# A change to a kernel

A Trainium2 kernel in raw Bass. Each change is traced through the code before it is run; then its result is given, and at the end why.

## The inputs

From the reference program:

~~~python
kernel_name = 'mk_hybrid_d1_jaxref_r8_58bbe9'
~~~

The reference program's inputs, by name, type and shape:

~~~text
L0_attn_a_x: float32 [16, 256, 128]
L0_attn_a_wq: float32 [16, 64, 128]
L0_attn_a_wk: float32 [16, 64, 128]
L0_attn_a_wv: float32 [16, 64, 128]
L0_attn_a_wo: float32 [128, 1024]
L0_attn_b_Wq: float32 [128, 128]
L0_attn_b_Wk: float32 [128, 128]
L0_attn_b_Wv: float32 [128, 128]
L0_attn_b_Wo: float32 [128, 128]
L0_attn_b_bo: float32 [128]
L0_ffn_slot_init: float32 [64, 128]
L0_ffn_w1: float32 [256, 64]
L0_ffn_b1: float32 [64]
L0_ffn_w2: float32 [64, 64]
L0_ffn_b2: float32 [64]
L0_ffn_tau: float32 [1]
L0_ffn_Wih: float32 [384, 128]
L0_ffn_Whh: float32 [384, 128]
L0_ffn_bih: float32 [384]
L0_ffn_bhh: float32 [384]
L0_ffn_wq: float32 [128, 32]
L0_ffn_bq: float32 [32]
L0_ffn_wk: float32 [128, 32]
L0_ffn_bk: float32 [32]
L0_ffn_wv: float32 [128, 128]
L0_ffn_bv: float32 [128]
L0_ffn_ln_g: float32 [128]
L0_ffn_ln_b: float32 [128]
L0_ffn_wvp: float32 [128, 128]
L0_ffn_bvp: float32 [128]
L0_ffn_wo: float32 [128, 128]
L0_ffn_bo: float32 [128]
~~~

## The kernel

This version passes the check below. Parts that the changes do not touch are left out, as marked.

~~~python
import concourse.bass as bass
from concourse import mybir
from contextlib import ExitStack
import numpy as np
F32 = mybir.dt.float32
F16 = mybir.dt.float16
BF16 = mybir.dt.bfloat16
ACT = mybir.ActivationFunctionType
ALU = mybir.AluOpType
X_AXIS = mybir.AxisListType.X
NB, SEQ, D = 16, 256, 128
NT = NB * SEQ // 128
QT = SEQ // 128
H = 16
EA = 64
EB = D // H
GA = H // 4
NS, TOPK, DQ, DH = 64, 8, D // 4, D // 2
EPS = 1e-5
V_UP = 32.0
CHUNKS = 2
CB = NB // CHUNKS
CT = CB * QT
PAIRS = CB // 2
MASKED = -1e30
TAKEN = -3e38
W = EA + 1
ROLLS = H // 2
HV = 9
TB = 8
class Chain:
    def __init__(self, eng, sem):
        self.eng, self.sem, self.count, self.looped = eng, sem, 0, 0
    def link(self, ins):
        self.count += 1
        ins.then_inc(self.sem, 1)
        self.eng.wait_ge(self.sem, self.looped + self.count)
    def enter(self, trip, per):
        self.looped, self.before, self.per = trip * per, self.count, per
    def leave(self, trips):
        assert self.count - self.before == self.per, (self.count - self.before, self.per)
        self.looped, self.count = 0, self.before + trips * self.per
def a_steps(first=False, last=False):
    steps = []
    for g in range(GA):
        prepare = not (last and g == GA - 1)
        def put(cond, *new):
            steps.extend((kind, g, n) for kind, n in new if cond)
        put(True, ("later", 0), ("exps", 0))
        put(prepare, ("qk", 0), ("masks", 0), ("qk", 1))
        put(prepare, ("lo", 0))
        put(True, ("later", 1), ("exps", 1))
        put(prepare, ("max", 0), ("v", 0), ("lo", 1))
        put(True, ("pv", 0))
        put(prepare, ("masks", 1), ("max", 1))
        put(g == 1 and not first, ("project", 0))
        put(not (first and g == 0), ("turn", 0))
        put(g == 2 and not last, ("apply", 0))
        put(True, ("pv", 1))
        put(g == 2 and not last, ("xt", 0))
        put(prepare, ("maxrow", 0))
        put(True, ("normal", 0))
        put(g == 1 and not last, ("norm", 0))
        put(last and g == 2, ("ffn_stats", 0))
        put(last and g == 3, ("ffn_apply", 0))
    return steps
def b_steps(par, former=True, before=True, ahead=True, ahead2=True):
    one, two = ahead, ahead2
    steps = []
    def put(cond, *names):
        if cond:
            steps.extend((n[0], par, n[1]) if isinstance(n, tuple) else (n, par, 0) for n in names)
    put(True, "soft")
    put(one, "v", ("roll", 0), ("roll", 1))
    put(before, "project")
    put(former, ("gather", 1))
    put(one, ("roll", 2))
    put(before, ("projects", 1))
    put(former, "normal")
    put(one, ("roll", 3))
    put(True, "sumexp")
# ... lines 82 to 85 left out
    put(before, ("projects", 3))
    put(one, ("dots", 0), ("roll", 5))
    put(before, "add")
    put(two, "norm")
    put(True, ("weigh", 2))
    put(one, ("roll", 6), ("flip", 0))
    put(two, "apply")
    put(one, ("roll", 7))
    put(two, "xt")
    put(one, ("dots", 1))
    put(True, ("gather", 0))
    put(two, "qk")
    put(one, ("flip", 1))
    return steps
A_PROLOGUE = [("norm", 3, 0), ("apply", 3, 0), ("xt", 3, 0), ("qk", 3, 0), ("masks", 3, 0), ("qk", 3, 1), ("lo", 3, 0),
              ("max", 3, 0), ("v", 3, 0), ("lo", 3, 1), ("masks", 3, 1), ("max", 3, 1), ("maxrow", 3, 0)]
A_EPILOGUE = [("turn", 0, 0), ("project", 0, 0)]
B_PROLOGUE = [("norm", 0, 0), ("apply", 0, 0), ("xt", 0, 0), ("qk", 0, 0), ("v", 1, 0)]
for m in range(ROLLS):
    B_PROLOGUE += [("roll", 1, m)] + ([("dots", 1, m // 4)] if m % 4 == 3 else [])
B_PROLOGUE += [("flip", 1, 0), ("flip", 1, 1), ("norm", 1, 0), ("apply", 1, 0), ("xt", 1, 0), ("qk", 1, 0)]
B_EPILOGUE = ([("project", 0, 0)] + [("projects", 0, m) for m in range(1, 4)] +
              [("gather", 0, 1), ("normal", 0, 0), ("ffn_stats", 0, 0), ("add", 0, 0), ("expand", 0, 0),
               ("ffn_apply", 0, 0), ("project", 1, 0)] + [("projects", 1, m) for m in range(1, 4)] + [("add", 1, 0)])
R_STEPS = ("qk", "v", "turn", "project", "xt", "maxrow")
def fills_of(steps):
    return [s for s in steps if s[0] in R_STEPS]
A_PLAN = [(A_PROLOGUE, -1, None), (a_steps(first=True), 0, None), (a_steps(), 1, NB - 2),
          (a_steps(last=True), NB - 1, None), (A_EPILOGUE, NB, None)]
B_PLAN = [(B_PROLOGUE, -1, None), (b_steps(0, former=False, before=False) + b_steps(1, before=False), 0, None),
          (b_steps(0) + b_steps(1), 1, NB // 2 - 2),
          (b_steps(0, ahead2=False) + b_steps(1, ahead=False, ahead2=False), NB // 2 - 1, None),
          (B_EPILOGUE, NB // 2, None)]
F_PLAN = [("stats", 1), ("hidden", 0), ("apply", 1), ("logits", 0), ("hidden", 1),
          ("logits", 1), ("top", 0), ("alpha", 0), ("read", 0), ("top", 1), ("slots", 0), ("inputs", 0), ("alpha", 1),
          ("read", 1), ("gates", 0), ("slots", 1), ("inputs", 1)]
LATER = ["gates", "candidate", "new", "qkv", "scores", "probs", "attend", "ynorm", "values", "out"]
# ... lines 123 to 125 left out
class Fill:
    def __init__(self, number, looped, former):
        self.bank, self.count, self.former = number % 2, number + 1 + looped, former
def run_plan(eng, plan, do, chain=None, per=0):
    number, history = 0, []
    for steps, index, trips in plan:
        mine = fills_of(steps)
        if trips:
            assert len(mine) % 2 == 0 and [f[0] for f in history[-2:]] == mine[-2:]
            with eng.Fori(0, trips) as i:
                if chain:
                    chain.enter(i, per)
                past, k = [(f, index - 1 + i) for f in mine[-2:]], 0
                for step in steps:
                    fill = None
                    if step[0] in R_STEPS:
                        fill = Fill(number + k, i * len(mine), past[-2])
                        past.append((step, index + i))
                        k += 1
                    do(step, index + i, fill)
            if chain:
                chain.leave(trips)
            history += [(f, index + trips - 1) for f in mine]
            number += trips * len(mine)
        else:
            for step in steps:
                fill = None
                if step[0] in R_STEPS:
                    fill = Fill(number, 0, history[-2] if len(history) >= 2 else None)
                    history.append((step, index))
                    number += 1
                do(step, index, fill)
PACK_NAMES = {
    "first": ["ident", "a_wqk", "a_wv"],
    "masks": ["identb", "mask_q", "mask_k", "onehot"],
    "rest": ["a_wo", "w2b", "tau", "w1a", "w1b", "b1", "slot", "slot_t", "wih_t", "whh_t", "bih", "bhh", "wq", "bq",
             "wk", "bk", "wv", "bv", "ln_g", "ln_b", "wvp", "wvp_t", "bvp", "wo", "bo", "heads", "rowmask", "b_wqkv",
# ... lines 163 to 165 left out
def build(nc, x_in, w_in, shapes, out):
    ctx = ExitStack()
    with ctx:
        def sb(name, shape, dt=F32, stage=ctx):
            return stage.enter_context(nc.sbuf_tensor(name, shape, dt))
        def sem(name):
            return ctx.enter_context(nc.semaphore(name))
        packs = {n: sb("w_" + n, list(p.shape), p.dtype) for n, p in w_in.items()}
        w = {}
        for pack, tile in packs.items():
            column = 0
            for name in PACK_NAMES[pack]:
                shape = shapes[name]
                size = int(np.prod(shape[1:]))
                flat = tile[0:shape[0], column:column + size]
                w[name] = flat if len(shape) == 2 else flat.rearrange(
# ... lines 182 to 185 left out
        ones = sb("ones", [128, 128])
        a_wqk_h, a_wqk_l = sb("a_wqk_h", [128, 8, 2, 128], F16), sb("a_wqk_l", [128, 8, 2, 128], F16)
        a_wv_h, a_wv_l = sb("a_wv_h", [128, H * EA], F16), sb("a_wv_l", [128, H * EA], F16)
        b_w_h, b_w_l = sb("b_w_h", [128, 3, 128], F16), sb("b_w_l", [128, 3, 128], F16)
        w2s = sb("w2s", [NS + 1, NS])
        inv_tau = sb("inv_tau", [NS + 1, 2])
        slot_mean, c1 = sb("slot_mean", [128, 1]), sb("c1", [DH, 1])
        brz = sb("brz", [128, 2])
        gate_h, hn_half = sb("gate_h", [128, 2, NS]), sb("hn_half", [128, NS])
        cmid, wcomb, crow = sb("cmid", [128, 1]), sb("wcomb", [128, 128]), sb("crow", [1, 128])
        minus_half, eps = sb("minus_half", [128, CT]), sb("eps", [128, CT])
        X = sb("X", [128, NT, D])
        stats, mv = sb("stats", [128, NT, 6]), sb("mv", [128, NT, 2])
        veps, rstd = sb("veps", [128, NT]), sb("rstd", [128, NT])
        xn = sb("xn", [128, QT, D])
        gate = sb("gate", [128, 1])
        xh, xl = sb("xh", [128, SEQ], F16), sb("xl", [128, SEQ], F16)
        a_vh, a_vl = sb("a_vh", [128, 2, QT, 4, W], F16), sb("a_vl", [128, 2, QT, 4, EA], F16)
        f_h = sb("f_h", [DH + 1, CT * 128])
        f_xs = [sb(f"f_xs{c}", [128, CT, D + 1]) for c in range(CHUNKS)]
        f_p = [sb(f"f_p{c}", [128, PAIRS, 2 * NS]) for c in range(CHUNKS)]
        with ExitStack() as in_f:
            f_xt = sb("f_xt", [128, CT * 128], stage=in_f)
            f_v8 = sb("f_v8", [128, CT, TOPK], stage=in_f)
            f_z, f_e = sb("f_z", [128, CT, NS], stage=in_f), sb("f_e", [128, CT, NS], stage=in_f)
            f_sum = sb("f_sum", [128, CT], stage=in_f)
            CHUNK_BUFFERS = {
                "al": [128, CT, NS],
                "alt": [128, CT // 2, 128], "den": [128, PAIRS], "si": [128, PAIRS, D], "sit": [128, 512],
                "r": [128, 512], "zg": [128, 512], "n": [128, 512], "t": [128, 512],
                "sn": [128, 512],
                "q": [DQ, 512], "k": [DQ, 512], "v": [128, PAIRS, D], "m": [128, PAIRS], "rs": [128, PAIRS],
                "s": [128, PAIRS, NS], "pt": [128, 512], "y": [128, PAIRS, D], "yt": [128, 512],
# ... lines 219 to 221 left out
        with ExitStack() as in_a:
            a_qk_h = sb("a_qk_h", [128, 2, 2, 2, SEQ], F16, stage=in_a)
            a_qk_l = sb("a_qk_l", [128, 2, 2, 2, SEQ], F16, stage=in_a)
            a_nm = sb("a_nm", [128, 2, QT, 128], BF16, stage=in_a)
            a_nmt = sb("a_nmt", [128, 2, SEQ], BF16, stage=in_a)
            a_p0 = sb("a_p0", [128, 2, 2, 2, SEQ], stage=in_a)
            a_p1 = sb("a_p1", [128, 2, 2, 2, 128], stage=in_a)
            a_ph0, a_pl0 = (sb("a_p%s0" % n, [128, 2, 2, 2, SEQ], F16, stage=in_a) for n in "hl")
            a_ph1, a_pl1 = (sb("a_p%s1" % n, [128, 2, 2, 2, 128], F16, stage=in_a) for n in "hl")
            a_rs = sb("a_rs", [128, QT, 4], stage=in_a)
            a_o = sb("a_o", [128, 2, QT, 4, EA], stage=in_a)
            a_ot = sb("a_ot", [128, 8, SEQ], stage=in_a)
        b_qt = sb("b_qt", [128, 2, SEQ])
        b_kh, b_kl = sb("b_kh", [128, 2, SEQ], F16), sb("b_kl", [128, 2, SEQ], F16)
        b_prod = sb("b_prod", [128, ROLLS, 2, SEQ])
        b_st = sb("b_st", [128, 2, 2 * SEQ])
# ... lines 238 to 244 left out
        banks = ctx.enter_context(nc.psum_tensor("PS", [128, 8, 512], F32))
        PS = [banks[:, i, :] for i in range(8)]
        R, T, M, O = PS[0:2], PS[2:4], PS[4:6], PS[6:8]
        TT, MM, OO = banks[:, 2:4, :], banks[:, 4:6, :], banks[:, 6:8, :]
        RB16 = [r[:, :].bitcast(BF16) for r in R]
        x_early, x_late, a_loaded, w_loaded = sem("x_early"), sem("x_late"), sem("a_loaded"), sem("w_loaded")
# ... lines 251 to 253 left out
        set_mm, set_ev, consts_set = sem("set_mm"), sem("set_ev"), sem("consts_set")
        def mm3(pe, dst, ah, al, bh, bl, start, stop):
            pe.matmul(dst, ah, bh, start=start, stop=False, skip_group_check=True)
            pe.matmul(dst, ah, bl, start=False, stop=False, skip_group_check=True)
            return pe.matmul(dst, al, bh, start=False, stop=stop, skip_group_check=True)
        def wait(eng, semaphore, value):
            if not (isinstance(value, int) and value <= 0):
                eng.wait_ge(semaphore, value)
        def one_tile(t):
            return slice(t, t + 1) if isinstance(t, int) else bass.ds(t, 1)
        def norm_stats(dve, link, X, tile, n, o=0):
            for t in range(n):
                ins = dve.bn_stats(stats[:, o + t, :], X[:, one_tile(tile + t), :].rearrange("p a d -> p (a d)"))
            link(ins)
            dve.memset(gate[:, :], 0.0)
            for t in range(n):
                ins = dve.bn_aggr(mv[:, o + t, :], stats[:, o + t, :])
            return ins
        def norm_rstd(pool, link, n, o=0):
            link(pool.tensor_tensor(veps[:, o:o + n], mv[:, o:o + n, 1], eps[:, 0:n], ALU.add))
            return pool.tensor_tensor(rstd[:, o:o + n], veps[:, o:o + n], minus_half[:, 0:n], ALU.pow)
        def norm_apply(dve, X, tile, n, dst, o=0):
            for t in range(n):
                ins = dve.tensor_scalar(dst[:, t, 0:D], X[:, one_tile(tile + t), :].rearrange("p a d -> p (a d)"),
                                        mv[:, o + t, 0:1], rstd[:, o + t:o + t + 1], ALU.subtract, ALU.mult)
            return ins
        f = {n: sem("f_" + n) for n in (
# ... lines 281 to 284 left out
        def early_norm(dve, link, kind, rep):
            k = rep * CHUNKS + 1
            if kind == "ffn_stats":
                norm_stats(dve, link, X, 0, CT, CT).then_inc(f["stats"], 1)
            else:
                dve.wait_ge(f["rstd"], k)
                norm_apply(dve, X, 0, CT, f_xs[0], CT).then_inc(f["normed"], 1)
        def early_rstd(pool, link, rep):
            pool.wait_ge(f["stats"], rep * CHUNKS + 1)
            norm_rstd(pool, link, CT, CT).then_inc(f["rstd"], 1)
        a_filled = sem("a_filled")
        a_stats, a_rstd, a_normed = sem("a_stats"), sem("a_rstd"), sem("a_normed")
        a_xh, a_xl = sem("a_xh"), sem("a_xl")
        a_hi, a_lo, a_values, a_maxrow = sem("a_hi"), sem("a_lo"), sem("a_values"), sem("a_maxrow")
        a_max_mm, a_maxed = sem("a_max_mm"), sem("a_maxed")
        a_exp_mm, a_exped, a_split, a_vhi = sem("a_exp_mm"), sem("a_exped"), sem("a_split"), sem("a_vhi")
        a_pv, a_normal, a_turned, a_added = sem("a_pv"), sem("a_normal"), sem("a_turned"), sem("a_added")
        def a_read(step, b):
            kind, g, j = step
            u = GA * b + g
            return {"qk": (a_lo, 2 * (u + 1) + j + 1), "v": (a_values, u + 2), "maxrow": (a_maxrow, u + 2),
                    "turn": (a_turned, u), "project": (a_added, b), "xt": (a_xl, b + 2)}[kind]
        def half(par):
            return slice(64 * par, 64 * par + 64)
        def a_tensor(pe):
            def do(step, b, fill):
                kind, g, j = step
                u = GA * b + g
                me, nx = g % 2, (g + 1) % 2
                if fill:
                    dst = R[fill.bank]
                    if fill.former:
                        wait(pe, *a_read(*fill.former))
                if kind == "xt":
                    pe.wait_ge(a_normed, b + 2)
                    for t in range(QT):
                        ins = pe.transpose(dst[:, t * 128:(t + 1) * 128], xn[:, t, :], ident[:, :])
                    ins.then_inc(a_filled, 1)
                elif kind == "qk":
                    pair = 2 * ((g + 1) % GA) + j
                    if g == GA - 1 and j == 0:
                        pe.wait_ge(a_xl, b + 2)
                    for z in range(2):
                        ins = mm3(pe, dst[:, z * SEQ:(z + 1) * SEQ], a_wqk_h[:, pair, z, :], a_wqk_l[:, pair, z, :],
                                  xh[:, :], xl[:, :], z == 0, z == 1)
                    ins.then_inc(a_filled, 1)
                elif kind == "v":
                    c = ((g + 1) % GA) * 4 * EA
                    for t in range(QT):
                        tok = slice(t * 128, t * 128 + 128)
                        ins = mm3(pe, dst[:, t * 256:(t + 1) * 256], xh[:, tok], xl[:, tok],
                                  a_wv_h[:, c:c + 256], a_wv_l[:, c:c + 256], t == 0, t == 1)
                    ins.then_inc(a_filled, 1)
                elif kind == "masks":
                    wait(pe, a_maxed, 2 * (u + 1) + j)
                    for par in range(2):
                        dst = M[par][:, 0:256] if j == 0 else M[par].rearrange("p (h k) -> p h k", h=2)[:, :, 128:256]
                        pe.matmul(dst, identb[:, :], w["mask_q"][:, 0:2, :], start=True, stop=False, skip_group_check=True)
                elif kind == "max":
                    if j == 0:
                        pe.wait_ge(a_hi, 2 * (u + 1) + 2)
                    wd = 128 * (j + 1)
                    for pair in range(2):
                        for par in range(2):
                            ins = pe.matmul(M[par][:, pair * wd:(pair + 1) * wd],
                                            a_qk_h[half(par), nx, pair, 0, j * 128:(j + 1) * 128],
                                            a_qk_h[half(par), nx, pair, 1, 0:wd], start=False, stop=pair == 1,
                                            skip_group_check=True)
                    ins.then_inc(a_max_mm, 1)
                elif kind == "maxrow":
                    pe.wait_ge(a_maxed, 2 * (u + 1) + 2)
                    for t in range(QT):
                        ins = pe.transpose(RB16[fill.bank][:, t * 128:(t + 1) * 128], a_nm[:, nx, t, :], identb[:, :])
                    ins.then_inc(a_filled, 1)
                elif kind == "later":
                    wait(pe, a_exped, 2 * u + j)
                    for par in range(2):
                        dst = T[par][:, 0:256] if j else T[par].rearrange("p (h q) -> p h q", h=2)[:, :, 0:128]
                        pe.matmul(dst, identb[:, :], w["mask_k"][:, :, :], start=True, stop=False, skip_group_check=True)
                elif kind == "exps":
                    if j == 0:
                        pe.wait_ge(a_lo, 2 * u + 2)
                    wd, keys, qs = 256 - 128 * j, slice(j * 128, (j + 1) * 128), slice(j * 128, 256)
                    for pair in range(2):
                        for k, q in ((a_qk_h, a_qk_h), (a_qk_h, a_qk_l), (a_qk_l, a_qk_h)):
                            for par in range(2):
                                pe.matmul(T[par][:, pair * wd:(pair + 1) * wd], k[half(par), me, pair, 1, keys],
                                          q[half(par), me, pair, 0, qs], start=False, stop=False,
                                          skip_group_check=True)
                    if j == 0:
                        pe.wait_ge(a_maxrow, u + 1)
                    for pair in range(2):
                        for par in range(2):
                            ins = pe.matmul(T[par][:, pair * wd:(pair + 1) * wd], w["onehot"][half(par), pair, :],
                                            a_nmt[half(par), me, qs], start=False, stop=pair == 1, skip_group_check=True)
                    ins.then_inc(a_exp_mm, 1)
                elif kind == "pv":
                    q = j
                    if q == 0:
                        pe.wait_ge(a_values, u + 1)
                        wait(pe, a_normal, u)
                    pe.wait_ge(a_split, 2 * u + q + 1)
                    for h in range(4):
                        pair, par = divmod(h, 2)
                        for k in range(q + 1):
                            ph, pl = (a_ph0, a_pl0) if k == 0 else (a_ph1, a_pl1)
                            at = slice(q * 128, (q + 1) * 128) if k == 0 else slice(0, 128)
                            first = h == 0 and k == 0
                            pe.matmul(O[q][:, h * W:(h + 1) * W], ph[:, me, par, pair, at], a_vh[:, me, k, h, :],
                                      start=first, stop=False, skip_group_check=True)
                            pe.matmul(O[q][:, h * W:h * W + EA], ph[:, me, par, pair, at], a_vl[:, me, k, h, :],
                                      start=False, stop=False, skip_group_check=True)
                            ins = pe.matmul(O[q][:, h * W:(h + 1) * W], pl[:, me, par, pair, at], a_vh[:, me, k, h, :],
                                            start=False, stop=h == 3 and k == q, skip_group_check=True)
                    ins.then_inc(a_pv, 1)
                elif kind == "turn":
                    if isinstance(b, int) and b == 0 and g == GA - 1:
                        pe.wait_ge(w_loaded, 16 * 2)
                    pe.wait_ge(a_normal, u)
                    for pair in range(2):
                        for t in range(QT):
                            c = (2 * pair + t) * 128
                            ins = pe.transpose(dst[:, c:c + 128], a_o[:, nx, t, 2 * pair:2 * pair + 2, :]
                                               .rearrange("p h e -> p (h e)"), ident[:, :])
                    ins.then_inc(a_filled, 1)
                elif kind == "project":
                    pe.wait_ge(a_turned, GA * b)
                    for t in range(QT):
                        for c in range(8):
                            ins = pe.matmul(dst[:, t * 128:(t + 1) * 128], a_ot[:, c, t * 128:(t + 1) * 128],
                                            w["a_wo"][:, c, :], start=c == 0, stop=c == 7)
                    ins.then_inc(a_filled, 1)
            run_plan(pe, A_PLAN, do)
        def a_scalar(act):
            def do(step, b, fill):
                kind, g, j = step
                u = GA * b + g
                me, nx = g % 2, (g + 1) % 2
                if kind in ("xt", "qk", "v", "turn"):
                    act.wait_ge(a_filled, fill.count)
                    src = R[fill.bank]
                if kind == "xt":
                    act.activation(xh[:, :], src[:, 0:SEQ], ACT.Copy).then_inc(a_xh, 1)
                elif kind == "qk":
                    act.activation(a_qk_h[:, nx, j, :, :].rearrange("p z t -> p (z t)"), src[:, :],
                                   ACT.Copy).then_inc(a_hi, 1)
                elif kind == "v":
                    act.activation(a_vh[:, nx, :, :, 0:EA], src[:, :].rearrange("p (t h e) -> p t h e", t=QT, h=4),
                                   ACT.Copy).then_inc(a_vhi, 1)
                elif kind == "exps":
                    act.wait_ge(a_exp_mm, 2 * u + j + 1)
                    for n, p in enumerate(((a_p0, a_p1)[j], (a_ph0, a_ph1)[j])):
                        ins = act.activation(p[:, me, :, :, :].rearrange("p a h q -> p a (h q)"),
                                             TT[:, :, 0:512 - 256 * j], ACT.Exp, scale=EA ** -0.5)
                    ins.then_inc(a_exped, 1)
                elif kind == "turn":
                    c = 2 * ((g - 1) % GA)
                    act.activation(a_ot[:, c:c + 2, :], src[:, :].rearrange("p (c t) -> p c t", c=2),
                                   ACT.Copy).then_inc(a_turned, 1)
            run_plan(act, A_PLAN, do)
        def a_vector(dve, chain):
            link, split = chain.link, {}
            def do(step, b, fill):
                kind, g, j = step
                u = GA * b + g
                me, nx = g % 2, (g + 1) % 2
                if kind in ("ffn_stats", "ffn_apply"):
                    early_norm(dve, link, kind, 0)
                elif kind == "norm":
                    if isinstance(b, int) and b == 0:
                        dve.wait_ge(x_late, 16)
                    norm_stats(dve, link, X, (b + 1) * QT, QT).then_inc(a_stats, 1)
                elif kind == "apply":
                    dve.wait_ge(a_rstd, b + 2)
                    norm_apply(dve, X, (b + 1) * QT, QT, xn).then_inc(a_normed, 1)
                elif kind == "xt":
                    dve.wait_ge(a_xh, b + 2)
                    dve.tensor_tensor(xl[:, :], R[fill.bank][:, 0:SEQ], xh[:, :], ALU.subtract).then_inc(a_xl, 1)
                elif kind == "qk":
                    split[j] = fill.bank
                elif kind == "lo":
                    dve.wait_ge(a_hi, 2 * (u + 1) + j + 1)
                    dve.tensor_tensor(a_qk_l[:, nx, j, :, :].rearrange("p z t -> p (z t)"), R[split[j]][:, :],
                                      a_qk_h[:, nx, j, :, :].rearrange("p z t -> p (z t)"),
                                      ALU.subtract).then_inc(a_lo, 1)
                elif kind == "v":
                    dve.wait_ge(a_vhi, u + 2)
                    dve.tensor_tensor(a_vl[:, nx, :, :, :], R[fill.bank][:, :].rearrange("p (t h e) -> p t h e", t=QT, h=4),
                                      a_vh[:, nx, :, :, 0:EA], ALU.subtract).then_inc(a_values, 1)
                elif kind == "max":
                    dve.wait_ge(a_max_mm, 2 * (u + 1) + j + 1)
                    dve.tensor_reduce(a_nm[:, nx, j, :].rearrange("p (a h) -> p a h", a=2)[:, :, 0:2],
                                      MM[:, :, 0:256 * (j + 1)].rearrange("p a (h k) -> p a h k", h=2),
                                      X_AXIS, ALU.max, negate=True).then_inc(a_maxed, 1)
                elif kind == "maxrow":
                    dve.wait_ge(a_filled, fill.count)
                    dve.tensor_copy(a_nmt[:, nx, :], RB16[fill.bank][:, 0:SEQ]).then_inc(a_maxrow, 1)
                elif kind == "normal":
                    dve.wait_ge(a_pv, 2 * u + 2)
                    o = OO[:, :, 0:4 * W].rearrange("p q (h e) -> p q h e", h=4)
                    link(dve.reciprocal(a_rs[:, :, :], o[:, :, :, EA:EA + 1].rearrange("p q h a -> p q (h a)")))
                    dve.tensor_tensor(a_o[:, me, :, :, :], o[:, :, :, 0:EA],
                                      a_rs[:, :, :].unsqueeze(3).to_broadcast([128, QT, 4, EA]),
                                      ALU.mult).then_inc(a_normal, 1)
                elif kind == "project":
                    dve.wait_ge(a_filled, fill.count)
                    xb = X[:, bass.ds((b - 1) * QT, QT), :]
                    dve.tensor_tensor(xb, R[fill.bank][:, 0:SEQ].rearrange("p (t d) -> p t d", t=QT), xb,
                                      ALU.add).then_inc(a_added, 1)
            run_plan(dve, A_PLAN, do, chain, 1 + GA)
            dve.wait_ge(a_added, NB)
        def a_gpsimd(pool, chain):
            def do(step, b, fill):
                kind, g, j = step
                u = GA * b + g
                if kind == "ffn_stats":
                    early_rstd(pool, chain.link, 0)
# ... lines 502 to 504 left out
                elif kind == "exps":
                    pool.wait_ge(a_exped, 2 * u + j + 1)
                    p, ph, pl = ((a_p0, a_ph0, a_pl0), (a_p1, a_ph1, a_pl1))[j]
                    pool.tensor_tensor(*(n[:, g % 2, :, :, :].rearrange("p a h q -> p (a h q)") for n in (pl, p, ph)),
                                       ALU.subtract).then_inc(a_split, 1)
            run_plan(pool, A_PLAN, do, chain, 1)
        b_filled = sem("b_filled")
# ... lines 512 to 517 left out
        def rolled_values(par, t, h0, n):
            v = b_v[:, par, t, h0:h0 + 1, 0:1]
            return bass.AP(v.tensor, v.offset, [list(v.ap[0]), [EB, n], [1, EB], [EB, H]])
        def rolled_exps(par, t, h0, n):
            x = b_e[:, par, t, 0:1, h0:h0 + 1]
            return bass.AP(x.tensor, x.offset, [list(x.ap[0]), [1, n], [0, EB], [H, H]])
        def b_read(step, i):
            kind, par, j = step
            b = 2 * i + par
            return {"qk": (b_lo, b + 3), "v": (b_values, b + 2), "project": (b_added, b - 1), "xt": (b_xl, b + 3)}[kind]
        def b_tensor(pe):
            bank = [None]
            def do(step, i, fill):
                kind, par, j = step
                b = 2 * i + par
                nx = 1 - par
                if fill:
                    dst = R[fill.bank]
                    if fill.former:
                        wait(pe, *b_read(*fill.former))
                if kind == "xt":
                    pe.wait_ge(b_normed, b + 3)
# ... lines 540 to 554 left out
                elif kind == "roll":
                    m = ROLLS * (b + 1) + j
                    if j == 0:
                        pe.wait_ge(b_lo, b + 2)
                    wait(pe, b_multiplied, m - 1)
                    for e in range(2):
                        pe.matmul(T[j % 2][:, e * SEQ:(e + 1) * SEQ], w["roll"][:, 2 * j + e, :], b_kh[:, nx, :],
# ... lines 562 to 565 left out
                elif kind == "dots":
                    pe.wait_ge(b_multiplied, ROLLS * (b + 1) + 4 * j + 4)
                    wait(pe, b_raised, 2 * b + j + 1)
                    for n in range(4):
                        ins = pe.matmul(M[j][32 * n:32 * n + 32, :], w["heads"][:, :],
                                        b_prod[:, 4 * j + n, :, :].rearrange("p e t -> p (e t)"), start=True, stop=True)
                    ins.then_inc(b_dotted, 1)
                elif kind == "flip":
                    pe.wait_ge(b_raised, 2 * (b + 1) + j + 1)
                    if j == 0:
                        wait(pe, b_shifted, b)
                    for t in range(QT):
                        for e in range(2):
# ... lines 579 to 598 left out
        def b_scalar(act):
            def do(step, i, fill):
# ... lines 601 to 605 left out
                if kind == "xt":
                    act.activation(xh[:, :], src[:, 0:SEQ], ACT.Copy).then_inc(b_xh, 1)
                elif kind == "qk":
                    act.activation(b_qt[:, par, :], src[:, 0:SEQ], ACT.Copy)
                    act.activation(b_kh[:, par, :], src[:, SEQ:2 * SEQ], ACT.Copy).then_inc(b_hi, 1)
                elif kind == "v":
                    wait(act, b_weighed, 3 * b)
                    for n in range(2):
                        ins = act.activation(b_v[:, 1 - par, :, n * H:(n + 1) * H, :].rearrange("p t h e -> p t (h e)"),
# ... lines 615 to 622 left out
                elif kind == "expand":
                    act.wait_ge(b_normal, b)
                    wait(act, b_added, b - 2)
                    for r in range(TB):
                        for t in range(QT):
# ... lines 628 to 631 left out
        def b_vector(dve, chain):
            link, bank = chain.link, [None]
            def do(step, i, fill):
# ... lines 635 to 643 left out
                elif kind == "xt":
                    dve.wait_ge(b_xh, b + 3)
                    dve.tensor_tensor(xl[:, :], R[fill.bank][:, 0:SEQ], xh[:, :], ALU.subtract).then_inc(b_xl, 1)
                elif kind == "qk":
                    dve.wait_ge(b_hi, b + 3)
                    dve.tensor_tensor(b_kl[:, par, :], R[fill.bank][:, SEQ:2 * SEQ], b_kh[:, par, :],
                                      ALU.subtract).then_inc(b_lo, 1)
                elif kind == "roll":
                    dve.wait_ge(b_rolled, ROLLS * (b + 1) + j + 1)
                    if j % 4 == 0:
                        wait(dve, b_dotted, 2 * b + j // 4 + 1)
                    dve.tensor_tensor(b_prod[:, j, :, :], T[j % 2][:, :].rearrange("p (e t) -> p e t", e=2),
                                      b_qt[:, 1 - par, :].unsqueeze(1).to_broadcast([128, 2, SEQ]),
                                      ALU.mult).then_inc(b_multiplied, 1)
                elif kind == "soft":
# ... lines 659 to 661 left out
                    dve.tensor_tensor(b_e[:, par, :, :, :], sc, b_m[:, :, :].unsqueeze(2).to_broadcast([128, QT, H, H]),
                                      ALU.subtract).then_inc(b_shifted, 1)
                elif kind == "sumexp":
                    dve.wait_ge(b_exped, b + 1)
# ... lines 666 to 681 left out
                elif kind == "normal":
                    wait(dve, b_expanded, b - 1)
                    dve.tensor_tensor(b_o[:, :, :, :].rearrange("p t h e -> p (t h) e"),
                                      b_s[:, 1 - par, :, :].rearrange("p t (h e) -> p (t h) e", e=EB),
# ... lines 686 to 700 left out
        def b_gpsimd(pool, chain):
            def do(step, i, fill):
# ... lines 703 to 709 left out
                elif kind == "weigh":
                    t, heads = ((0, range(HV, H)), (1, range(0, H // 2)), (1, range(H // 2, H)))[j]
                    if j == 0:
                        pool.wait_ge(b_exped, b + 1)
                        pool.wait_ge(b_values, b + 1)
                        wait(pool, b_gathered, b)
                    elif j == 1:
                        wait(pool, b_normal, b)
                    for h in heads:
                        ins = pool.tensor_tensor(b_w8[:, t, h, :, :],
# ... lines 720 to 723 left out
        GROUPS = CT // 4
        def f_order(t):
            b, q = divmod(t, QT)
            return (b // 2) * 4 + q * 2 + b % 2
        def f_plan(do, rep):
            for kind, c in F_PLAN:
                do(kind, c, c + rep * CHUNKS + 1)
        def f_banks(c):
            return PS[4 * c:4 * c + 4], (PS[6:8], PS[4:6])[c]
        def f_tensor(pe, rep):
            def do(kind, c, k):
                v = chunk[c]
                B, L = f_banks(c)
                if kind == "hidden":
                    pe.wait_ge(f["normed"], k)
                    if c == 0:
                        pe.wait_ge((a_added, b_added)[rep], NB)
                    for n in range(GROUPS):
                        wait(pe, f["xt_ev"], (k - 1) * GROUPS + n - 1 if (c or n >= 2) else 0)
                        for t in range(4):
                            ins = pe.transpose(PS[n % 2][:, t * 128:(t + 1) * 128], v["xs"][:, 4 * n + t, 0:D], ident[:, :])
# ... lines 745 to 832 left out
            def router(pe, c, k, n):
                pe.wait_ge(f["xt_ev"], (k - 1) * GROUPS + n + 1)
                wait(pe, f["gelu"], (k - 1) * GROUPS + n - 1 if (c or n >= 2) else 0)
                pe.matmul(PS[2 + n % 2][0:DH, :], w["w1a"][:, :], f_xt[:, n * 512:(n + 1) * 512],
                          start=True, stop=True).then_inc(f["h_mm"], 1)
            f_plan(do, rep)
        def f_scalar(act, rep):
            def do(kind, c, k):
                v = chunk[c]
                B = f_banks(c)[0]
# ... lines 843 to 888 left out
        def f_vector(dve, rep, chain):
            link = chain.link
            def pairs(ap):
                return ap.rearrange("p (a d) -> p a d", a=PAIRS)
            def slots(ap):
                return ap.rearrange("p (b s) -> p b s", s=NS)
            def do(kind, c, k):
                v = chunk[c]
                B, L = f_banks(c)
# ... lines 898 to 959 left out
                elif kind == "scores":
# ... lines 961 to 963 left out
                    dve.tensor_tensor(v["s"][:, :, :], sc, v["m"][:, :].unsqueeze(2).to_broadcast([128, PAIRS, NS]),
                                      ALU.subtract).then_inc(f["score"], 1)
                elif kind == "probs":
                    dve.wait_ge(f["score_exp"], k)
# ... lines 968 to 1000 left out
        def f_gpsimd(pool, rep, chain):
            def do(kind, c, k):
                if kind == "stats":
                    pool.wait_ge(f["stats"], k)
                    norm_rstd(pool, chain.link, CT).then_inc(f["rstd"], 1)
                elif kind == "attend":
                    pool.wait_ge(f["ystats"], k)
                    norm_rstd(pool, chain.link, PAIRS, c * CT).then_inc(f["yrstd"], 1)
            f_plan(do, rep)
        def set_tensor(pe):
            pe.wait_ge(w_loaded, 16 * 2)
            for n in range(3):
                pe.matmul(PS[4][:, n * NS:(n + 1) * NS], w["whh_t"][:, n * 128:(n + 1) * 128], w["slot_t"],
                          start=True, stop=True)
            pe.matmul(PS[5][:, 0:1], w["slot"], ones[0:NS, 0:1], start=True, stop=True)
            pe.matmul(PS[6][:, 0:1], w["wvp"], w["ln_b"], start=True, stop=True)
            pe.matmul(PS[7][:, 0:128], w["wvp_t"], w["wo"], start=True, stop=True).then_inc(set_mm, 1)
            pe.wait_ge(set_ev, 1)
            pe.matmul(PS[4][0:DH, 0:1], w["w1b"], slot_mean[:, :], start=True, stop=True)
            pe.matmul(PS[5][0:1, 0:128], cmid[:, :], w["wo"], start=True, stop=True).then_inc(set_mm, 1)
            pe.wait_ge(consts_set, 1)
        def set_vector(dve, link):
            dve.wait_ge(w_loaded, 16 * 2)
            link(dve.tensor_tensor(brz[:, :], w["bih"][:, 0:2], w["bhh"][:, 0:2], ALU.add))
            dve.wait_ge(set_mm, 1)
# ... lines 1026 to 1042 left out
        def _(sp):
            early = 2 * QT
            sp.dma_start(X[:, 0:early, :], x_in[:, 0:early, :]).then_inc(x_early, 16)
            for n in ("first", "masks"):
                sp.dma_start(packs[n][:, :], w_in[n]).then_inc(a_loaded, 16)
            sp.dma_start(X[:, early:NT, :], x_in[:, early:NT, :]).then_inc(x_late, 16)
            for n in ("rest", "rolls"):
                sp.dma_start(packs[n][:, :], w_in[n]).then_inc(w_loaded, 16)
            for c in range(CHUNKS):
                sp.wait_ge(f["added"], (CHUNKS + c + 1) * 4)
                sp.dma_start(out[:, c * CT:(c + 1) * CT, :], X[:, c * CT:(c + 1) * CT, :]).then_inc(stored, 16)
            sp.wait_ge(stored, 16 * CHUNKS)
# ... lines 1055 to 1072 left out
        def _(act):
            act.wait_ge(dve_set, 1)
            a_scalar(act)
            act.wait_ge(consts_set, 1)
            f_scalar(act, 0)
            b_scalar(act)
            f_scalar(act, 1)
        @block.vector
        def _(dve):
# ... lines 1082 to 1090 left out
            dve.scalar_tensor_tensor(a_wv_l[:, :], w["a_wv"][:, :], V_UP, a_wv_h[:, :],
                                     ALU.mult, ALU.subtract).then_inc(dve_set, 1)
            a_vector(dve, chain)
            set_vector(dve, link)
# ... lines 1095 to 1098 left out
        def _(pe):
            pe.wait_ge(pool_set, 1)
            pe.wait_ge(dve_set, 1)
            a_tensor(pe)
            set_tensor(pe)
            f_tensor(pe, 0)
            b_tensor(pe)
            f_tensor(pe, 1)
def token_of_partition():
    return np.array([16 * h + 8 * t + r for t in range(2) for h in range(8) for r in range(8)])
# ... lines 1109 to 1120 left out
    for pair in range(2):
# ... lines 1122 to 1127 left out
def kernel(**inputs):
    import concourse.bacc as bacc
    from concourse.bass_utils import run_bass_kernel_spmd
    def get(name):
        return np.asarray(inputs[name])
    def ffn(name):
        return get("L0_ffn_" + name)
    def column(v):
        return v.reshape(-1, 1)
    def flat_t(v):
        return v.reshape(H * EA, D).T
# ... lines 1139 to 1163 left out
    x_in = nc.dram_tensor("x_dram", list(x.shape), F32, kind="ExternalInput").ap()
    w_in = {}
    for pack, names in PACK_NAMES.items():
# ... lines 1167 to 1173 left out
        w_in[pack] = nc.dram_tensor(pack + "_dram", list(a.shape), mybir.dt.from_np(a.dtype), kind="ExternalInput").ap()
    out = nc.dram_tensor("out_dram", list(x.shape), F32, kind="ExternalOutput").ap()
# ... lines 1176 to 1181 left out
~~~

## The check

Each version is built for the chip and then run in the instruction-level simulator with its race detector on. The run must end, and the outputs must be finite and agree with the reference within bounds. A version can fail by a data race, a semaphore race, a deadlock, NaN or inf, wrong values, a read of memory that it has not written, or a refusal by the build. The simulator fills memory that was never written with NaN and refuses most reads of bytes that still belong to an earlier tile.

## Change 1, to the kernel above

~~~diff
--- before.py
+++ after.py
@@ -44,22 +44,23 @@
     steps = []
     for g in range(GA):
         prepare = not (last and g == GA - 1)
+        begun = not (first and g == 0)
         def put(cond, *new):
             steps.extend((kind, g, n) for kind, n in new if cond)
+        put(prepare, ("qk", 0), ("masks", 0), ("qk", 1), ("lo", 0))
+        put(not (first and g < 2), ("turn", 0))
         put(True, ("later", 0), ("exps", 0))
-        put(prepare, ("qk", 0), ("masks", 0), ("qk", 1))
-        put(prepare, ("lo", 0))
+        put(prepare, ("lo", 1), ("max", 0))
+        put(begun, ("pv", 0))
+        put(prepare, ("v", 0), ("masks", 1), ("max", 1))
+        put(begun, ("pv", 1))
+        put(g == 2 and not last, ("apply", 0))
         put(True, ("later", 1), ("exps", 1))
-        put(prepare, ("max", 0), ("v", 0), ("lo", 1))
-        put(True, ("pv", 0))
-        put(prepare, ("masks", 1), ("max", 1))
+        put(prepare, ("vlo", 0))
+        put(begun, ("normal", 0))
         put(g == 1 and not first, ("project", 0))
-        put(not (first and g == 0), ("turn", 0))
-        put(g == 2 and not last, ("apply", 0))
-        put(True, ("pv", 1))
         put(g == 2 and not last, ("xt", 0))
         put(prepare, ("maxrow", 0))
-        put(True, ("normal", 0))
         put(g == 1 and not last, ("norm", 0))
         put(last and g == 2, ("ffn_stats", 0))
         put(last and g == 3, ("ffn_apply", 0))
@@ -98,8 +99,8 @@
     put(one, ("flip", 1))
     return steps
 A_PROLOGUE = [("norm", 3, 0), ("apply", 3, 0), ("xt", 3, 0), ("qk", 3, 0), ("masks", 3, 0), ("qk", 3, 1), ("lo", 3, 0),
-              ("max", 3, 0), ("v", 3, 0), ("lo", 3, 1), ("masks", 3, 1), ("max", 3, 1), ("maxrow", 3, 0)]
-A_EPILOGUE = [("turn", 0, 0), ("project", 0, 0)]
+              ("lo", 3, 1), ("max", 3, 0), ("v", 3, 0), ("masks", 3, 1), ("max", 3, 1), ("vlo", 3, 0), ("maxrow", 3, 0)]
+A_EPILOGUE = [("turn", 0, 0), ("pv", 0, 0), ("pv", 0, 1), ("normal", 0, 0), ("turn", 1, 0), ("project", 1, 0)]
 B_PROLOGUE = [("norm", 0, 0), ("apply", 0, 0), ("xt", 0, 0), ("qk", 0, 0), ("v", 1, 0)]
 for m in range(ROLLS):
     B_PROLOGUE += [("roll", 1, m)] + ([("dots", 1, m // 4)] if m % 4 == 3 else [])
@@ -200,7 +201,7 @@
         xn = sb("xn", [128, QT, D])
         gate = sb("gate", [128, 1])
         xh, xl = sb("xh", [128, SEQ], F16), sb("xl", [128, SEQ], F16)
-        a_vh, a_vl = sb("a_vh", [128, 2, QT, 4, W], F16), sb("a_vl", [128, 2, QT, 4, EA], F16)
+        a_vh, a_vl = sb("a_vh", [128, GA, QT, 4, W], F16), sb("a_vl", [128, GA, QT, 4, EA], F16)
         f_h = sb("f_h", [DH + 1, CT * 128])
         f_xs = [sb(f"f_xs{c}", [128, CT, D + 1]) for c in range(CHUNKS)]
         f_p = [sb(f"f_p{c}", [128, PAIRS, 2 * NS]) for c in range(CHUNKS)]
@@ -303,7 +304,7 @@
             kind, g, j = step
             u = GA * b + g
             return {"qk": (a_lo, 2 * (u + 1) + j + 1), "v": (a_values, u + 2), "maxrow": (a_maxrow, u + 2),
-                    "turn": (a_turned, u), "project": (a_added, b), "xt": (a_xl, b + 2)}[kind]
+                    "turn": (a_turned, u - 1), "project": (a_added, b), "xt": (a_xl, b + 2)}[kind]
         def half(par):
             return slice(64 * par, 64 * par + 64)
         def a_tensor(pe):
@@ -381,33 +382,33 @@
                 elif kind == "pv":
                     q = j
                     if q == 0:
-                        pe.wait_ge(a_values, u + 1)
-                        wait(pe, a_normal, u)
-                    pe.wait_ge(a_split, 2 * u + q + 1)
+                        pe.wait_ge(a_values, u)
+                        wait(pe, a_normal, u - 1)
+                    pe.wait_ge(a_split, 2 * u + q - 1)
                     for h in range(4):
                         pair, par = divmod(h, 2)
                         for k in range(q + 1):
                             ph, pl = (a_ph0, a_pl0) if k == 0 else (a_ph1, a_pl1)
                             at = slice(q * 128, (q + 1) * 128) if k == 0 else slice(0, 128)
                             first = h == 0 and k == 0
-                            pe.matmul(O[q][:, h * W:(h + 1) * W], ph[:, me, par, pair, at], a_vh[:, me, k, h, :],
+                            pe.matmul(O[q][:, h * W:(h + 1) * W], ph[:, nx, par, pair, at], a_vh[:, (g - 1) % GA, k, h, :],
                                       start=first, stop=False, skip_group_check=True)
-                            pe.matmul(O[q][:, h * W:h * W + EA], ph[:, me, par, pair, at], a_vl[:, me, k, h, :],
+                            pe.matmul(O[q][:, h * W:h * W + EA], ph[:, nx, par, pair, at], a_vl[:, (g - 1) % GA, k, h, :],
                                       start=False, stop=False, skip_group_check=True)
-                            ins = pe.matmul(O[q][:, h * W:(h + 1) * W], pl[:, me, par, pair, at], a_vh[:, me, k, h, :],
+                            ins = pe.matmul(O[q][:, h * W:(h + 1) * W], pl[:, nx, par, pair, at], a_vh[:, (g - 1) % GA, k, h, :],
                                             start=False, stop=h == 3 and k == q, skip_group_check=True)
                     ins.then_inc(a_pv, 1)
                 elif kind == "turn":
-                    if isinstance(b, int) and b == 0 and g == GA - 1:
-                        pe.wait_ge(w_loaded, 16 * 2)
-                    pe.wait_ge(a_normal, u)
+                    pe.wait_ge(a_normal, u - 1)
                     for pair in range(2):
                         for t in range(QT):
                             c = (2 * pair + t) * 128
-                            ins = pe.transpose(dst[:, c:c + 128], a_o[:, nx, t, 2 * pair:2 * pair + 2, :]
+                            ins = pe.transpose(dst[:, c:c + 128], a_o[:, me, t, 2 * pair:2 * pair + 2, :]
                                                .rearrange("p h e -> p (h e)"), ident[:, :])
                     ins.then_inc(a_filled, 1)
                 elif kind == "project":
+                    if isinstance(b, int) and b == 1:
+                        pe.wait_ge(w_loaded, 16 * 2)
                     pe.wait_ge(a_turned, GA * b)
                     for t in range(QT):
                         for c in range(8):
@@ -429,7 +430,7 @@
                     act.activation(a_qk_h[:, nx, j, :, :].rearrange("p z t -> p (z t)"), src[:, :],
                                    ACT.Copy).then_inc(a_hi, 1)
                 elif kind == "v":
-                    act.activation(a_vh[:, nx, :, :, 0:EA], src[:, :].rearrange("p (t h e) -> p t h e", t=QT, h=4),
+                    act.activation(a_vh[:, (g + 1) % GA, :, :, 0:EA], src[:, :].rearrange("p (t h e) -> p t h e", t=QT, h=4),
                                    ACT.Copy).then_inc(a_vhi, 1)
                 elif kind == "exps":
                     act.wait_ge(a_exp_mm, 2 * u + j + 1)
@@ -438,7 +439,7 @@
                                              TT[:, :, 0:512 - 256 * j], ACT.Exp, scale=EA ** -0.5)
                     ins.then_inc(a_exped, 1)
                 elif kind == "turn":
-                    c = 2 * ((g - 1) % GA)
+                    c = 2 * ((g - 2) % GA)
                     act.activation(a_ot[:, c:c + 2, :], src[:, :].rearrange("p (c t) -> p c t", c=2),
                                    ACT.Copy).then_inc(a_turned, 1)
             run_plan(act, A_PLAN, do)
@@ -468,9 +469,11 @@
                                       a_qk_h[:, nx, j, :, :].rearrange("p z t -> p (z t)"),
                                       ALU.subtract).then_inc(a_lo, 1)
                 elif kind == "v":
+                    split[2] = fill.bank
+                elif kind == "vlo":
                     dve.wait_ge(a_vhi, u + 2)
-                    dve.tensor_tensor(a_vl[:, nx, :, :, :], R[fill.bank][:, :].rearrange("p (t h e) -> p t h e", t=QT, h=4),
-                                      a_vh[:, nx, :, :, 0:EA], ALU.subtract).then_inc(a_values, 1)
+                    dve.tensor_tensor(a_vl[:, (g + 1) % GA, :, :, :], R[split[2]][:, :].rearrange("p (t h e) -> p t h e", t=QT, h=4),
+                                      a_vh[:, (g + 1) % GA, :, :, 0:EA], ALU.subtract).then_inc(a_values, 1)
                 elif kind == "max":
                     dve.wait_ge(a_max_mm, 2 * (u + 1) + j + 1)
                     dve.tensor_reduce(a_nm[:, nx, j, :].rearrange("p (a h) -> p a h", a=2)[:, :, 0:2],
@@ -480,10 +483,10 @@
                     dve.wait_ge(a_filled, fill.count)
                     dve.tensor_copy(a_nmt[:, nx, :], RB16[fill.bank][:, 0:SEQ]).then_inc(a_maxrow, 1)
                 elif kind == "normal":
-                    dve.wait_ge(a_pv, 2 * u + 2)
+                    dve.wait_ge(a_pv, 2 * u)
                     o = OO[:, :, 0:4 * W].rearrange("p q (h e) -> p q h e", h=4)
                     link(dve.reciprocal(a_rs[:, :, :], o[:, :, :, EA:EA + 1].rearrange("p q h a -> p q (h a)")))
-                    dve.tensor_tensor(a_o[:, me, :, :, :], o[:, :, :, 0:EA],
+                    dve.tensor_tensor(a_o[:, nx, :, :, :], o[:, :, :, 0:EA],
                                       a_rs[:, :, :].unsqueeze(3).to_broadcast([128, QT, 4, EA]),
                                       ALU.mult).then_inc(a_normal, 1)
                 elif kind == "project":
~~~

### Trace

1. Hunks in order, no judgement yet.
   - `a_steps`: reorders the steps. `qk`, `masks` 0, `lo` 0 and `turn` move ahead of `exps`; `pv` and `normal` run one group later (`begun`); a `vlo` step is new; `turn` starts at g=2 of the first batch.
   - `A_PROLOGUE`, `A_EPILOGUE`: `vlo` is added, and the last `pv`, `normal`, `turn`, `project` are drained.
   - `a_vh`, `a_vl`: 2 slots become GA=4.
   - `a_read`: `turn` gives `(a_turned, u - 1)`.
   - `a_tensor`: `pv` thresholds and slots, `turn` threshold and `a_o` parity; the `w_loaded` wait goes from `turn` to `project`.
   - `a_scalar`: `a_vh` slot, and `a_ot` column `(g - 2) % GA`.
   - `a_vector`: `v` only records its bank, `vlo` subtracts, `normal` is shifted.

2. Do R fills keep their parity? Each g fills `qk0, qk1, turn, v, maxrow`, with `project` added at g=1 and `xt` at g=2. That gives 5+6+6+5 = 22, which is even. The first batch ends in `v, maxrow` of g=3, as the loop body does, so the assertion on `history[-2:]` holds. The DVE chain has four `normal` links and one `norm` link per trip: 5 = `1 + GA`.

3. `pv` counts. At u it handles group u-1.
   - u=1: `a_values` >= 1 (prologue `vlo`), `a_normal` >= 0, `a_split` >= 1 and 2. Group 0's exps raise `a_split` to 1 and 2.
   - u=30: values 30, normal 29, split 59 and 60; group 29 gives 59 and 60.
   - u=64 (epilogue): split 127 and 128, `a_pv` reaches 128.
   
   `normal` waits `2 * u`, which is 2, 60 and 128. These counts agree.

4. Buffers under the delay.
   - ACT's exps at u overwrites `a_ph0[me]`, last used by group u-2, which `pv` read at u-1. PE's exps increment at u follows that `pv`; matmuls complete in program order, so ACT's wait on `a_exp_mm` covers it. That `pv` had waited for the pool's split, so `a_p0` is free also.
   - `a_vh`: at u the write goes to slot (g+1)%4 and the read to (g-1)%4, two apart. The previous reader of the written slot is `pv` at u-2, earlier on PE than the `v` fill.
   - The ones column of `a_vh` is set in lines left out, so its coverage of slots 2 and 3 cannot be read. The growth is 2080 + 2048 bytes per partition; the total cannot be formed.

5. `turn` and `a_o`. `normal` at u writes `a_o[nx]`, group u-1; `turn` at u reads `a_o[me]`, group u-2, after `a_normal` >= u-1. First `turn`: u=2, needs 1, and raises `a_turned` to 1 = u-1. Last: u=65, needs 64, raises it to 64. `project` at b=16 waits 64. The column `2 * ((g - 2) % GA)` at g=1 is 6, group 3 of the former batch. The next `turn` (g=2) overwrites columns 0 and 1 only after its own fill, later on PE than `project`. Closed.

6. Does early `qk` overwrite `a_qk_h[nx]` under exps of u-1? PE's `qk0` at u follows `exps` 1 of u-1, and ACT waits on `a_filled`; closed. `xt` at g=2 comes after that group's `v`, so `xh` and `xl` are free.

7. Can the order lock? `qk0` at u waits for `vlo` of u-1 (or for `project` or `xt` of that step); `qk1` waits for `maxrow` of u-1; `turn` waits for `lo` 0; `v` waits for `lo` 1. On DVE `lo` 0 and `lo` 1 lead the group and need only `a_hi`, for which ACT needs the two `qk` fills. `vlo` needs `a_vhi`, which ACT gives before exps 1. `maxrow` on DVE follows `normal`, whose `pv` precedes `maxrow` on PE. In the first batch at g<2, `v` has former `qk0`, also answered by `lo` 0. No cycle appears.

8. The moved weights wait. Before: in `turn`, `if isinstance(b, int) and b == 0 and g == GA - 1: pe.wait_ge(w_loaded, 16 * 2)`. Batch 0 is a plain plan entry, `(a_steps(first=True), 0, None)`, so b is the int 0 and the wait was emitted. After: in `project`, `if isinstance(b, int) and b == 1`. Which calls of `project` have b as the int 1?
   - First batch: `put(g == 1 and not first, ("project", 0))` emits none.
   - Entry `(a_steps(), 1, NB - 2)`: `with eng.Fori(0, trips) as i:` and `do(step, index + i, fill)`. Here b is 1 plus a loop register, an expression and no Python int. The same file treats it so: `one_tile` picks `bass.ds` for a non-int and `wait` tests for int. The condition is False when the body is traced.
   - Last batch: b=15. Epilogue: b=16. Both ints, neither 1.
   
   So the wait is emitted nowhere in `a_tensor`.

9. What does it leave open? `project` reads `w["a_wo"][:, c, :]`. `a_wo` is in the `"rest"` pack, which SP loads with `sp.dma_start(packs[n][:, :], w_in[n]).then_inc(w_loaded, 16)`, last in its queue, after `x_late`. Could another wait cover it? PE's remaining wait on `w_loaded` is in `set_tensor`, after `a_tensor`. DVE's is in `set_vector`, after `a_vector`. DVE's `x_late` wait concerns an earlier DMA; the Trainium skill says that DMAs through one engine or queue are not ordered for completion and that the full semaphore count is what shows landed data. `a_loaded` counts other packs. The start-up lines behind `pool_set` and `dve_set` are partly left out; no printed line there takes in `w_loaded`.

10. Consequence: from trip 0 of the loop, PE reads SBUF bytes that a DMA writes, with no ordering edge. In time the load may well land before batch 1's `project`, so values could come out right, but the pair is unordered on every schedule.

11. Weighing. The delayed pipeline's counts, parities and slots close; the unseen ones column and the space total stay as small doubts. The dead condition on `w_loaded` is certain from printed lines and is met at the first `project`. The forecast is a data race between the `"rest"` load and PE's read of `a_wo`.

Verdict before the run: it fails with a data race (chance of passing: 6 in 100).

### Result

The version failed with a data race.

~~~text
RaceCondition: Single-core race (core 0)
READ(w_rest) without proper synchronization with prior op WRITE(w_rest) that updates w_loaded to 16, but this READ only waited on w_loaded >= 0. The prior op is SDMA packets on HWDGE queue of SP (qSPDynamicHW) engines 0,1,2,3,4,5,6,7,8,9,10,11,12,13,14,15 (#4 on engine 0).
Prior Instruction I-56 :  SP DMACopy out=[dt.float32@w_rest_set:[[4597, 128], [1, 4597]]] in=[dt.float32@rest_dram_set:[[4597, 128], [1, 4597]]] queue=qSPDynamicHW mode=Copy oob_is_err=True cce_op=AluOpType.bypass single_packet=False ant_dge_precooked=True  update:S[w_loaded]+=16
Current Instruction I-3375 :  PE Matmult wait:S[a_turned]>=R[PE_tmp_3102] out=[dt.float32@PS_set+512:[[4096, 128], [1, 128]]] in=[dt.float32@w_rest_set:[[4597, 128], [1, 128]], dt.float32@a_ot_set:[[2048, 128], [1, 128]]] start_tensor_calc=True stop_tensor_calc=False tile_size=(128, 128) tile_position=(0, 0) 
~~~

## Trying a fix

Steps 8 and 9 found this: the read of `w_rest` by I-3375 is the first `project` matmul, left at `w_loaded` >= 0 after I-56's load. A repair must supply the full count of 32 before that read; at `project`, an unconditional wait keeps the change's placement.

~~~diff
--- before.py
+++ after.py
@@ -408,6 +408,5 @@
                     ins.then_inc(a_filled, 1)
                 elif kind == "project":
-                    if isinstance(b, int) and b == 1:
-                        pe.wait_ge(w_loaded, 16 * 2)
+                    pe.wait_ge(w_loaded, 16 * 2)
                     pe.wait_ge(a_turned, GA * b)
                     for t in range(QT):
~~~

Every `project`, loop trips included, now waits for 32, which both loads on `w_loaded` reach together, so the read of `a_wo` follows the landed data. Later trips find the count already met, and SP issues both loads without waiting on PE, so no cycle arises. The remaining doubt is the ones column of `a_vh` in slots 2 and 3, set in left-out lines. Chance of passing: 83 in 100.

The patched version passed the check.

The pass confirms the cause and the cure: each `project` now follows both loads counted by `w_loaded`; the patched version was not run on a chip. From the second `project` on, the wait is already met and adds no order. Only the intended build-once guard is given up. One wait in batch 0's `turn` at g=3 would also do. The forecast's doubt about the ones column rested on left-out lines.

## Why change 1 failed

The rule comes from the Trainium skill's DMA page: only the full semaphore count shows that data landed. With two loads adding 16 each to `w_loaded`, that count is 32. Before the change, the wait in `turn` at batch 0, g=3, was built, because batch 0 is a plain plan entry; on PE's queue it stood before every `project`. A chip has the same missing order; whether the load would really be late was not run.

The trace in hindsight. The forecast was right, by the true cause. Step 8 decided it: it listed the calls of `project` and found the int 1 at none; step 9 ruled out the other printed waits. The message confirms the pair.

One detail is false. Step 9 calls the `"rest"` load "last in its queue"; the loop `for n in ("rest", "rolls")` issues the `"rolls"` load after it, and the output stores follow. Nothing in the forecast rests on it.

The ones column of `a_vh` and the space total (step 4) rested on left-out lines. The patched version keeps four slots, so its pass settles both for the check.

To carry over. When a wait guarded by `isinstance(b, int)` is moved to another step, list each value of `b` with which that step is traced; inside `Fori` it can be an expression, as here, so the guard may never be true and the DMA's reader goes unordered.
